# A change to a kernel

A Trainium2 kernel in raw Bass. Each change is traced through the code before it is run; then its result is given, and at the end why.

## The inputs

From the reference program:

~~~python
kernel_name = 'mk_early_fusion_embed_d1_tok_img768_r4_d04811'
~~~

The reference program's inputs, by name, type and shape:

~~~text
x: float32 [32, 3, 224, 224]
x_txt: int32 [32, 128]
itok_BS_0_4095: int32 [32, 128]
L0_tok_ln1_g: float32 [768]
L0_tok_ln1_b: float32 [768]
L0_tok_W_proj: float32 [768, 192]
L0_tok_b_proj: float32 [192]
L0_tok_ln2_g: float32 [192]
L0_tok_ln2_b: float32 [192]
L0_tok_pos_embedding: float32 [1, 197, 192]
L0_tok_cls_token: float32 [1, 1, 192]
L0_txt_token_has_int: float32 [50257]
L0_txt_token_signed_norm: float32 [50257]
L0_txt_token_log_norm: float32 [50257]
L0_txt_token_is_zero: float32 [50257]
L0_txt_token_is_one: float32 [50257]
L0_txt_token_is_pow2: float32 [50257]
L0_txt_var_family_onehot: float32 [1024, 64]
L0_txt_var_family_id: int32 [1024]
L0_txt_var_outer_norm: float32 [1024]
L0_txt_var_inner_norm: float32 [1024]
L0_txt_var_has_outer: float32 [1024]
L0_txt_var_has_inner: float32 [1024]
L0_txt_var_group_id: int32 [1024]
L0_txt_ln_g: float32 [85]
L0_txt_ln_b: float32 [85]
L0_txt_W1: float32 [85, 64]
L0_txt_b1: float32 [64]
L0_txt_W2: float32 [64, 192]
L0_txt_b2: float32 [192]
L0_txt_scale: float32 []
L0_attn_gamma: float32 [192]
L0_attn_W_in: float32 [384, 192]
L0_attn_b_in: float32 [384]
L0_attn_conv_w: float32 [384, 4]
L0_attn_A: float32 [384, 16]
L0_attn_Bp: float32 [384, 16]
L0_attn_C: float32 [384, 16]
L0_attn_W_out: float32 [192, 384]
L0_attn_b_out: float32 [192]
L0_ffn_Ws: float32 [192, 8]
L0_ffn_bs: float32 [8]
L0_ffn_W1: float32 [8, 192, 768]
L0_ffn_b1: float32 [8, 768]
L0_ffn_W2: float32 [8, 768, 192]
L0_ffn_b2: float32 [8, 192]
~~~

## The kernel

This version passes the check below. Parts that the changes do not touch are left out, as marked.

~~~python
from contextlib import ExitStack
import concourse.bass as bass
from concourse import mybir
F32 = mybir.dt.float32
I32 = mybir.dt.int32
ALU = mybir.AluOpType
ACT = mybir.ActivationFunctionType
AX = mybir.AxisListType
B = 32
D = 192
HD = D // 2
IMG, PATCH, CH = 224, 16, 3
# ... lines 13 to 45 left out
NB = 4
# ... lines 47 to 56 left out
def bank(nc, ctx, name, shape):
    t = ctx.enter_context(nc.psum_tensor(name, [128, 512], F32))
# ... lines 59 to 65 left out
def embed_images(nc, io, dr, keep):
    with ExitStack() as ctx:
        def sb(name, shape, dt=F32):
            return ctx.enter_context(nc.sbuf_tensor(name, shape, dt))
        def sem(name):
            return ctx.enter_context(nc.semaphore(name))
# ... lines 72 to 83 left out
        pos = sb("pos", [R, GRID, D])
        yg = keep["yg"]
        st = sb("st1", [R, GRID, 2, 6])
        mx = [sb(f"mx1{j}", [R, GRID]) for j in range(2)]
        ve = [sb(f"ve1{j}", [R, GRID]) for j in range(2)]
        dev = sb("dev1", [R, GRID, 4])
        d2 = sb("d21", [R, GRID])
        m2 = sb("m21", [R, GRID])
        rs = [sb(f"rs1{j}", [R, GRID]) for j in range(2)]
        nb = [sb(f"nb1{j}", [R, GRID]) for j in range(2)]
        sty = sb("sty", [R, GRID, 6])
        muy = sb("muy", [R, GRID])
        dfy = sb("dfy", [R, GRID])
        vey = sb("vey", [R, GRID])
        rsy = sb("rsy", [R, GRID])
        cls = sb("cls", [B, 2, D])
        cls_row = sb("cls_row", [B, HR])
        zrow = sb("zrow", [B, HALO * HR])
        idr = sb("idr", [B, 2, TXT], I32)
        idf = sb("idf", [B, 2, TXT])
        vt = sb("vt", [128, NVAR // 128, 70])
        vcol = sb("vcol", [128, 4, NVAR // 128])
        vint = sb("vint", [128, 2, NVAR // 128], I32)
        ps_t = [[bank(nc, ctx, f"ps_t{j}{k}", [128, 3, R]) for k in range(2)]
                for j in range(2)]
        ps_y = [bank(nc, ctx, f"ps_y{j}", [R, D]) for j in range(2)]
        ps_b = bank(nc, ctx, "ps_b", [R, D])
        ps_i = bank(nc, ctx, "ps_i", [TXT, 2, B])
        x_in = [[sem(f"x_in{j}{n}") for n in range(2)] for j in range(2)]
        w_in = sem("w_in")
        w_ready = sem("w_ready")
        x_std = sem("x_std")
        x_sqrt = sem("x_sqrt")
        x_rstd = sem("x_rstd")
        x_normed = sem("x_normed")
        turned = sem("turned")
        turned_out = sem("turned_out")
        projected = sem("projected")
        y_taken = sem("y_taken")
        bias_mm = sem("bias_mm")
        y_var = sem("y_var")
        y_sqrt = sem("y_sqrt")
        y_mid = sem("y_mid")
        y_scaled = sem("y_scaled")
        row_done = sem("row_done")
        tick = keep["tick"]
        y_out = keep["y_out"]
        assert NGRP == NY + 1
        pos_in = sem("pos_in")
        cls_ok = sem("cls_ok")
        step = sem("step1")
        const = sem("const1")
        ids = sem("token_ids")
        gath = keep["gathered"]
        tab = sem("var_tab")
        IDS_IN, IDS_FLOAT, IDS_TURNED, IDS_READY = 32, 33, 34, 36
# ... lines 140 to 146 stand in the diff
        bv = io["L0_tok_ln1_b"].rearrange("(n p c) -> p n c", p=128, c=CH)
        posv = io["L0_tok_pos_embedding"]
        h0 = dr["h0"]
        PIECES = ((0, 8), (8, GRID))
        W_LOADS = 6
        @block.sync
        def _(sp):
            def whole(g):
                for b in BORDER:
                    sp.dma_start(xg[g][b:R:GB, :, :].rearrange("r (c p) w -> r c (p w)", c=CH),
                                 xv[g * GB + b].rearrange("h c p w -> h c (p w)")).then_inc(x_in[g % 2][0], 16)
            whole(0)
            sp.dma_start(vt[:, :, 0:NF], io["L0_txt_var_family_onehot"].rearrange("(p j) f -> p j f", p=128)
                          ).then_inc(tab, 16)
            for n, name in enumerate(["var_outer_norm", "var_inner_norm", "var_has_outer", "var_has_inner"]):
                sp.dma_start(vcol[:, n, :], io["L0_txt_" + name].rearrange("(p j) -> p j", p=128)).then_inc(tab, 16)
            for n, name in enumerate(["var_family_id", "var_group_id"]):
                sp.dma_start(vint[:, n, :], io["L0_txt_" + name].rearrange("(p j) -> p j", p=128)).then_inc(tab, 16)
            for b in BORDER:
                sp.dma_start(pos[b:R:GB, :, :].rearrange("r w d -> r (w d)"),
                             posv[0, 1:1 + NIMG, :].rearrange("(h w) d -> h (w d)", w=GRID)).then_inc(pos_in, 16)
            sp.dma_start(cls[:, 0, :], posv[0, 0, :].partition_broadcast(B)).then_inc(pos_in, 16)
            sp.dma_start(cls[:, 1, :], io["L0_tok_cls_token"][0, 0, :].partition_broadcast(B)).then_inc(pos_in, 16)
            whole(1)
            sp.wait_ge(tab, TAB_MADE)
            sp.dma_start(dr["var_tab"].rearrange("(p j) f -> p (j f)", p=128), vt[:].rearrange("p j f -> p (j f)")
                          ).then_inc(tab, 16)
            tables.store(sp)
            for g in range(2, NGRP):
                for n, (lo, hi) in enumerate(PIECES):
                    sp.wait_ge(x_normed, GRID * (g - 2) + hi)
                    for b in BORDER:
                        for c in range(CH):
                            sp.dma_start(xg[g % 2][b:R:GB, c * PATCH:(c + 1) * PATCH,
                                                   lo * PATCH:hi * PATCH],
                                         xv[g * GB + b][:, c, :, lo * PATCH:hi * PATCH]).then_inc(x_in[g % 2][n], 16)
            for g in range(NGRP):
                for lo, hi in ((0, GRID),) if g + 1 < NGRP else ((0, CUT), (CUT, GRID)):
                    sp.wait_ge(row_done, GRID * g + hi)
                    for b in BORDER:
                        row = (g * GB + b) * LP + 1
                        sp.dma_start(h0[row:row + NIMG, :].rearrange("(h w) d -> h (w d)", w=GRID)[:, lo * HR:hi * HR],
                                     yg[g % NY][b:R:GB, lo:hi, :].rearrange("r w d -> r (w d)")
                                     ).then_inc(y_out[min(g, 1)], 16)
        @block.gpsimd
        def _(pool):
            pool.memset(keep["ident"][:], 0.0).then_inc(const, 1)
            pool.memset(keep["before"][:], 1.0).then_inc(const, 1)
            pool.memset(keep["shift"][:], 0.0).then_inc(const, 1)
            pool.memset(keep["ones"][:], 1.0).then_inc(const, 1)
            pool.wait_ge(const, 4)
            pool.affine_select(out=keep["ident"][:], in_=keep["ident"][:], compare_op=ALU.not_equal, fill=1.0,
                               base=0, pattern=[[-1, 128]], channel_multiplier=1).then_inc(const, 1)
            pool.affine_select(out=keep["before"][:], in_=keep["before"][:], compare_op=ALU.is_gt, fill=0.0,
                               base=0, pattern=[[1, 128]], channel_multiplier=-1).then_inc(const, 1)
            pool.affine_select(out=keep["shift"][:], in_=keep["shift"][:], compare_op=ALU.not_equal, fill=1.0,
# ... lines 203 to 218 left out
        @block.scalar
# ... lines 220 to 276 left out
        @block.tensor
# ... lines 278 to 312 left out
        @block.vector
# ... lines 314 to 476 left out
def embed_text(nc, io, dr, keep):
    with ExitStack() as ctx:
        def sb(name, shape, dt=F32):
            return ctx.enter_context(nc.sbuf_tensor(name, shape, dt))
        def sem(name):
            return ctx.enter_context(nc.semaphore(name))
# ... lines 483 to 489 left out
        ft = sb("ft", [128, B, FEAT])
        mo = sb("mo", [128, B, 4 * NF + 2])
        sel = sb("sel", [128, B, 2, NF])
        pk = sb("pk", [128, HB, 4 * NF])
        ps4 = sb("ps4", [128, B, 4])
        pc = sb("pc", [128, B, 2])
        io64 = sb("io64", [128, NF])
        tf = sb("tf", [128, B])
        ff = sb("ff", [128, B, 2])
        va = sb("va", [128, B])
        va2 = sb("va2", [128, B])
        tlv = sb("tlv", [128, B])
        shi = sb("shi", [128, 2, B])
        rc = sb("rc", [128, B])
        posn = sb("posn", [128, 1])
        st = sb("stt", [128, B, 6])
        ve = sb("vet", [128, B])
        mu = sb("mut", [128, B])
        df = sb("dft", [128, B])
        nz = sb("nzt", [128, B])
        xt = [sb(f"xtt{j}", [FEAT, 4, 128]) for j in range(2)]
        ht = [sb(f"htt{j}", [NF + 1, 4, 128]) for j in range(2)]
        ot = [sb(f"ott{j}", [128, 4, HR]) for j in range(4)]
        w1 = sb("w1t", [FEAT, NF])
        w2 = sb("w2t", [NF + 1, D])
        sc = sb("sct", [NF + 1, 1])
        lg = sb("lgt", [FEAT, 1])
        lb = sb("lbt", [FEAT, 1])
        bb = sb("bbt", [NF, 1])
        gam = sb("gam4", [HD, 2])
        win_row = sb("win_row", [128, E // 128, D])
        wout_row = sb("wout_row", [HD, 2, E])
        pp = [bank(nc, ctx, f"pp{j}", [128, 512]) for j in range(2)]
        pt = [bank(nc, ctx, f"pt{j}", [FEAT, 4, 128]) for j in range(2)]
        po = [bank(nc, ctx, f"po{j}", [128, 2, 256]) for j in range(2)]
        ph = [bank(nc, ctx, f"ph{j}", [128, 512]) for j in range(2)]
        w_in = sem("tw_in")
        iot = sem("iot")
        step = sem("step2")
        mo_ready = sem("mo_ready")
        summed = sem("summed")
        sum_taken = sem("sum_taken")
        ft_copied = sem("ft_copied")
        ft_std = sem("ft_std")
        ft_sqrt = sem("ft_sqrt")
        ft_scale = sem("ft_scale")
        ft_ready = sem("ft_ready")
        w2_ready = sem("w2_ready")
        turned = sem("t_turned")
        xt_ready = sem("t_xt")
        hid = sem("t_hid")
        ht_ready = sem("t_ht")
        outp = sem("t_outp")
        taken = sem("t_taken")
        rows_done = sem("t_rows")
        stored = [sem("t_st0"), sem("t_st1")]
# ... lines 546 to 552 stand in the diff
        def _(sp):
            sp.dma_start(w1[:], io[T + "W1"]).then_inc(w_in, 16)
            sp.dma_start(w2[0:NF, :], io[T + "W2"]).then_inc(w_in, 16)
            sp.dma_start(w2[NF:NF + 1, :], io[T + "b2"].unsqueeze(0)).then_inc(w_in, 16)
            sp.dma_start(sc[:], io[T + "scale"].partition_broadcast(NF + 1)).then_inc(w_in, 16)
            with nc.allow_non_contiguous_dma(reason="one value per partition"):
                sp.dma_start(lg[:], io[T + "ln_g"].unsqueeze(1)).then_inc(w_in, 16)
                sp.dma_start(lb[:], io[T + "ln_b"].unsqueeze(1)).then_inc(w_in, 16)
                sp.dma_start(bb[:], io[T + "b1"].unsqueeze(1)).then_inc(w_in, 16)
                sp.dma_start(gam[:], io["L0_attn_gamma"].rearrange("(k p) -> p k", p=HD)).then_inc(p_in, 16)
            sp.dma_start(win_row[:, :, :], io["L0_attn_W_in"].rearrange("(k p) d -> p k d", p=128)).then_inc(p_in, 16)
            sp.dma_start(wi[HD:HD + 1, 1, :], io["L0_attn_b_in"].unsqueeze(0)).then_inc(p_in, 16)
            for n in range(2):
                sp.dma_start(wout_row[:, n, :], io["L0_attn_W_out"][n * HD:(n + 1) * HD, :]).then_inc(p_in, 16)
            hv = dr["h0"].rearrange("(b t) d -> t b d", t=LP)
            for n in range(NG4):
                sp.wait_ge(rows_done, n + 1)
                if n >= 2:
                    sp.wait_ge(stored[n % 2], 16 * (n // 2))
                sp.dma_start(hv[1 + NIMG:L, 4 * n:4 * n + 4, :], ot[n % 4][:]).then_inc(stored[n % 2], 16)
            for j in range(2):
                sp.wait_ge(stored[j], 16 * (NG4 // 2))
            sp.wait_ge(keep["y_out"][0], 16 * GB)
            sp.wait_ge(keep["y_out"][1], 16 * GB * NGRP)
        @block.gpsimd
        def _(pool):
            pool.iota(io64[:], pattern=[[1, NF]], base=0, channel_multiplier=0,
                      allow_small_or_imprecise_dtypes=True).then_inc(iot, 1)
            pool.iota(posn[:], pattern=[[0, 1]], base=0, channel_multiplier=1,
                      allow_small_or_imprecise_dtypes=True).then_inc(iot, 1)
            pool.wait_ge(iot, 2)
            for j in range(2):
                pool.memset(ht[j][NF:NF + 1, :, :], 1.0).then_inc(iot, 1)
            pool.wait_ge(iot, 4)
        @block.vector
        def _(dve):
            done = [0]
            def link(ins):
                done[0] += 1
                ins.then_inc(step, 1)
                dve.wait_ge(step, done[0])
            tt, ts = dve.tensor_tensor, dve.tensor_scalar
            dve.tensor_copy(shi[:, 0, :], tk[:, :, 2])
            dve.tensor_copy(shi[:, 1, :], tk[:, :, 1]).then_inc(mo_ready, 1)
            ts(ff[:, :, :], vri[:, :, 68:70], 0.0, None, ALU.max)
            ts(va2[:, :], vri[:, :, 69], 0.0, None, ALU.is_gt)
            ts(tf[:, :], keep["tid"][:, :], 2.5, None, ALU.is_gt)
            link(ts(va[:, :], tk[:, :, 0], 0.0, None, ALU.is_gt))
            link(tt(va[:, :], va[:, :], tf[:, :], ALU.mult))
            link(tt(tlv[:, :], tk[:, :, 2], va[:, :], ALU.mult))
            def inputs(u):
                s = slice(u * HB, (u + 1) * HB)
                def bc(ap):
                    return ap.unsqueeze(2).to_broadcast([128, HB, NF])
                cols = io64[:, :].unsqueeze(1).to_broadcast([128, HB, NF])
                tt(sel[:, s, 0, :], vri[:, s, 68:69].to_broadcast([128, HB, NF]), cols, ALU.is_equal)
# ... lines 609 to 685 left out
        @block.scalar
# ... lines 687 to 735 left out
        @block.tensor
# ... lines 737 to 881 left out
           self.mex[:, :].unsqueeze(1).to_broadcast([EB, NBLK * NS, Q]), ALU.mult).then_inc(self.argument, 1)
        link(tt(t1[:], a, tap(3), ALU.mult))
        link(tt(lags[:, 0, :, :], abc[:, 1, :, :], abc[:, 2, :, :], ALU.mult))
        for j in (2, 1):
            link(tt(t1[:], t1[:], tap(j), ALU.add))
            link(tt(t1[:], t1[:], a, ALU.mult))
        link(tt(t1[:], t1[:], tap(0), ALU.add))
        link(tt(c2[:], t1[:], lags[:, 0, :, :], ALU.mult))
        for lag in (1, 2):
            link(tt(lags[:, lag, :, :], lags[:, lag - 1, :, :], a, ALU.mult))
        n = NS // 2
        while n:
            link(tt(lags[:, :, :, 0:n], lags[:, :, :, 0:n], lags[:, :, :, n:2 * n], ALU.add))
            n //= 2
        for lag in range(3):
            col = kr[:, :, HALO + Q - 1 - lag]
            link(tt(col, lags[:, lag, :, 0], cw[:, :, 3], ALU.mult))
            for j in range(1, lag + 1):
                link(tt(u3[:], lags[:, lag - j, :, 0], cw[:, :, 3 - j], ALU.mult))
                link(tt(col, col, u3[:], ALU.add))
        pool.wait_ge(self.powers, 1)
        link(tt(ex[:].rearrange("p k n q -> p (k n) q"), ex[:].rearrange("p k n q -> p (k n) q"),
                c2[:].rearrange("p k n -> p (k n)").unsqueeze(2).to_broadcast([EB, NBLK * NS, Q]), ALU.mult))
        n = NS // 2
        while n > 1:
            link(tt(ex[:, :, 0:n, :], ex[:, :, 0:n, :], ex[:, :, n:2 * n, :], ALU.add))
            n //= 2
        link(tt(kr[:, :, 0:Q], ex[:, :, 0, :], ex[:, :, 1, :], ALU.add))
        pool.sem_inc(self.done_k, 1)
def hold(eng, tick):
    eng.sem_inc(tick, 1)
def normalise_in(nc, io, dr, keep, xn):
    with ExitStack() as ctx:
        def sb(name, shape, dt=F32):
            return ctx.enter_context(nc.sbuf_tensor(name, shape, dt))
        def sem(name):
            return ctx.enter_context(nc.semaphore(name))
        TS = 8
        NS4 = Q // TS
        PARTS4 = ((0, 2), (2, 4), (4, 7), (7, NS4 + 1))
        h = sb("h4", [CB, Q, HR])
        st = h[:, :, D:HR]
        df = sb("df4", [CB, Q])
        vv = sb("vv4", [CB, 2, Q])
        zs = sb("zs4", [CB, Q])
        nz = sb("nz4", [CB, Q])
        z = [[sb(f"z4{j}{k}", [CB, 2, D]) for k in range(2)] for j in range(2)]
        pz = [[bank(nc, ctx, f"pz{j}{k}", [HD, 4, CB]) for k in range(2)] for j in range(2)]
        h_in = [sem(f"h_in{n}") for n in range(len(PARTS4))]
        step = sem("s4")
        var_ok = sem("var4")
        root = sem("root4")
        zs_ok = sem("zs4s")
        ready = [sem("z_ready0"), sem("z_ready1")]
        turned = [sem("z_turned0"), sem("z_turned1")]
        taken = [sem("z_taken0"), sem("z_taken1")]
# ... lines 938 to 944 stand in the diff
            return TS * lo, min(TS * hi, Q)
        def scatter_cols(t):
            full = xn[0:HD, :, :, :]
            return full[:, :, :, HALO:HALO + LP].rearrange("p k b (c t) -> p k b c t", c=NCHUNK)[:, :, :, :, bass.ds(t, 1)]
        def turned_token(j, k, i):
            return pz[j][k][:, 2 * i:2 * i + 2, :].rearrange("p k (b c) -> p k b c", c=NCHUNK).unsqueeze(4)
        def token(t):
            return h[:, bass.ds(t, 1), 0:D].rearrange("p a d -> p (a d)")
        @block.sync
        def _(sp):
            hv = dr["h0"].rearrange("(p t) d -> p t d", t=Q)
            for n in range(len(PARTS4)):
                lo, hi = tokens(n)
                sp.dma_start(h[:, lo:hi, :], hv[:, lo:hi, :]).then_inc(h_in[n], 16)
        @block.gpsimd
        def _(pool):
            pool.memset(xn[0:HD, :, :, 0:HALO], 0.0).then_inc(ones, 1)
# ... lines 962 to 967 stand in the diff
            tt, ts, stt = dve.tensor_tensor, dve.tensor_scalar, dve.scalar_tensor_tensor
            def link(ins):
                done[0] += 1
                ins.then_inc(step, 1)
                dve.wait_ge(step, done[0])
            def moments(n):
                lo, hi = tokens(n)
                link(dve.memset(zs[:, lo:hi], 0.0))
                tt(mu[:, lo:hi], st[:, lo:hi, 1], st[:, lo:hi, 4], ALU.add)
                tt(vv[:, 1, lo:hi], st[:, lo:hi, 2], st[:, lo:hi, 5], ALU.add)
                link(tt(df[:, lo:hi], st[:, lo:hi, 1], st[:, lo:hi, 4], ALU.subtract))
                ts(mu[:, lo:hi], mu[:, lo:hi], 0.5, None, ALU.mult)
                ts(vv[:, 1, lo:hi], vv[:, 1, lo:hi], 1.0 / D, None, ALU.mult)
                link(tt(df[:, lo:hi], df[:, lo:hi], df[:, lo:hi], ALU.mult))
                link(stt(out=vv[:, 1, lo:hi], in0=df[:, lo:hi], scalar=0.25, in1=vv[:, 1, lo:hi], op0=ALU.mult,
                         op1=ALU.add))
                ts(vv[:, 0, lo:hi], vv[:, 1, lo:hi], EPS, None, ALU.add).then_inc(var_ok, 1)
            def scales(n):
                lo, hi = tokens(n)
                s = zs[:, lo:hi]
                dve.wait_ge(root, n + 1)
                link(dve.reciprocal(rs[:, lo:hi], vv[:, 0, lo:hi]))
                link(tt(s, vv[:, 1, lo:hi], rs[:, lo:hi], ALU.mult))
                link(ts(s, s, 1e-6, None, ALU.add))
                link(dve.reciprocal(s, s))
                link(tt(s, s, rs[:, lo:hi], ALU.mult))
                stt(out=nz[:, lo:hi], in0=mu[:, lo:hi], scalar=-1.0, in1=s, op0=ALU.mult, op1=ALU.mult
                    ).then_inc(zs_ok, 1)
                dve.wait_ge(zs_ok, n + 1)
            def take(m, k):
                dve.wait_ge(turned[1], 2 * m + k + 1)
                hold(dve, tick_d)
                for i in range(2):
                    c = dve.tensor_copy(scatter_cols(TS * m + 4 * k + 2 + i), turned_token(1, k, i))
                c.then_inc(taken[1], 1)
            def make(m, k):
                for i in range(2):
                    t = TS * m + 4 * k + 2 + i
                    c = ts(z[1][k][:, i, :], token(t), zs[:, bass.ds(t, 1)], nz[:, bass.ds(t, 1)], ALU.mult, ALU.add)
                c.then_inc(ready[1], 1)
            def statistics(n):
                dve.wait_ge(h_in[n], 16)
                moments(n)
            statistics(0)
            scales(0)
            make(0, 0)
            make(0, 1)
            for n, (lo, hi) in enumerate(PARTS4):
                if n:
                    scales(n)
                more = n + 1 < len(PARTS4)
                if more:
                    statistics(n + 1)
                if hi > 1:
                    with dve.Fori(max(lo, 1), min(hi, NS4)) as m:
# ... lines 1023 to 1028 left out
        @block.scalar
# ... lines 1030 to 1059 left out
        @block.tensor
# ... lines 1061 to 1071 left out
                for k in range(2):
                    for j in range(2):
                        turn(m, j, k)
            turn(NS4, 0, 0)
XU = CB // 4
IU = EB // 4
TU = [4] * 10 + [3] * 14
UNITS = XU + IU + len(TU)
XHEAD = 8
NYT = 4
def unit_order(last):
    order = [("I", n) for n in range(IU)]
    if last:
        return order + [("T", n) for n in range(len(TU))]
    order += [("X", n) for n in range(XHEAD)]
    for n in range(len(TU)):
        order += [("T", n), ("X", XHEAD + n)]
    assert len(order) == UNITS and XHEAD + len(TU) == XU
    return order
def mix(nc, io, dr, keep, xn):
    with ExitStack() as ctx:
        def sb(name, shape, dt=F32):
            return ctx.enter_context(nc.sbuf_tensor(name, shape, dt))
        def sem(name):
            return ctx.enter_context(nc.semaphore(name))
        x = sb("x5", [W, EB, CB])
        y = sb("y5", [CB, Q, EB])
        gp = [sb(f"gp{j}", [96, GE * GPW + 32]) for j in range(3)]
        lg = [sb(f"lg{j}", [96, GE * NS]) for j in range(3)]
        sm = [sb(f"sm{j}", [CB, GE * NS]) for j in range(2)]
        ht = [sb(f"hs{j}", [128, B, NCHUNK]) for j in range(2)]
        rr = [sb(f"rr{j}", [128, Q]) for j in range(2)]
        bd = [sb(f"bd{j}", [128, GE, Q]) for j in range(2)]
        mc = sb("mc5", [128, NBLK * NG, GE])
        aq = sb("aq5", [128, NBLK * NG])
        yt = [sb(f"yt{j}", [EB, 4, CB]) for j in range(NYT)]
        pa = [bank(nc, ctx, f"pa{j}", [128, 4, 128]) for j in range(4)]
        pst = bank(nc, ctx, "pst", [128, B, NCHUNK])
        pb = [bank(nc, ctx, f"pb{j}", [128, 4, Q]) for j in range(2)]
        setup = sem("set5")
        aq_ok = sem("aq_ok")
        g_in = [sem(f"g_in{j}") for j in range(3)]
        p_ok = sem("p_ok")
        unit = sem("unit")
        free = [sem("free_act"), sem("free_dve")]
        s_ok = [sem("s_ok_act"), sem("s_ok_dve")]
        st_ok = sem("st_ok")
        h_ok = sem("h_ok")
        r_ok = sem("r_ok")
        bd_ok = sem("bd_ok")
        inter = sem("inter")
        added = sem("added")
        step = sem("s5")
        stored = [sem(f"yst{j}") for j in range(NYT)]
        tick = keep["tick"]
# ... lines 1127 to 1133 stand in the diff
        def cols(j, e):
            return gp[j][0:W, e * GPW:e * GPW + 128]
        @block.sync
        def _(sp):
            def load(k, g, done=None):
                j = g % 3
                if done is not None:
                    sp.wait_ge(unit, done)
                    hold(sp, tick_s)
                first = k * EB + g * GE
                src = bass.AP(tensor=dr["kd"].tensor, offset=first * KREV, ap=[[1, 96], [KREV, GE], [1, Q]])
                sp.dma_start(gp[j][:, 0:GE * GPW].rearrange("r (e q) -> r e q", q=GPW)[:, :, 0:Q], src
                             ).then_inc(g_in[j], 16)
                lamsrc = bass.AP(tensor=dr["lamd"].tensor, offset=first * NS, ap=[[0, 96], [1, GE * NS]])
                sp.dma_start(lg[j][:], lamsrc).then_inc(g_in[j], 16)
            def body(k, last):
                for g in range(3, NG):
                    load(k, g, start(k) + 2 * (g - 2))
                if not last:
                    for g in range(3):
                        load(k + 1, g, start(k) + 2 * (NG - 2 + g))
                for m, (kind, n) in enumerate(unit_order(last)):
                    if kind == "T":
                        t0 = sum(TU[:n])
                        sp.wait_ge(free[m % 2], start(k) // 2 + m // 2 + 3)
                        hold(sp, tick_s)
                        sp.dma_start(dr["yd"][bass.ds(k * EB, EB), t0 * CB:(t0 + TU[n]) * CB],
                                     yt[n % NYT][:, 0:TU[n], :].rearrange("e t c -> e (t c)")
                                     ).then_inc(stored[n % NYT], 16)
            for g in range(3):
                load(0, g)
            with sp.Fori(0, NBLK - 1) as k:
                body(k, False)
            body(NBLK - 1, True)
            for j in range(NYT):
                sp.wait_ge(stored[j], 16 * (NBLK * len(TU) // NYT + 1))
        @block.gpsimd
        def _(pool):
            for j in range(3):
                pool.memset(gp[j][:, GE * GPW:], 0.0).then_inc(setup, 1)
            for j in range(2):
                pool.memset(ht[j][:, :, 0], 0.0).then_inc(setup, 1)
            pool.tensor_tensor(mc[:], own[:, :].unsqueeze(1).to_broadcast([128, NBLK * NG, GE]),
                               c2c[:, :].unsqueeze(2).to_broadcast([128, NBLK * NG, GE]), ALU.mult).then_inc(setup, 1)
            pool.wait_ge(setup, 6)
            pool.sem_inc(inter, 4)
            with pool.Fori(0, NBLK) as k:
                for g in range(NG):
                    n = k * NG + g
                    pool.wait_ge(r_ok, n + 1)
                    hold(pool, tick_p)
                    pool.wait_ge(inter, 2 * n + 2)
                    hold(pool, tick_p)
                    pool.tensor_tensor(bd[g % 2][:], rr[g % 2][:, :].unsqueeze(1).to_broadcast([128, GE, Q]),
                                       mc[:, bass.ds(n, 1), :].rearrange("p a e -> p (a e)").unsqueeze(2)
# ... lines 1189 to 1209 left out
        @block.scalar
# ... lines 1211 to 1245 left out
        @block.vector
# ... lines 1247 to 1294 left out
        @block.tensor
# ... lines 1296 to 1367 left out
def project_route(nc, io, dr, keep, late):
    with ExitStack() as ctx:
        def sb(name, shape, dt=F32):
            return ctx.enter_context(nc.sbuf_tensor(name, shape, dt))
        def sem(name):
            return ctx.enter_context(nc.semaphore(name))
# ... lines 1374 to 1411 left out
        bm = sb("bm", [CB, CB])
        pad = sb("pad", [CB, Q])
        orow = sb("orow", [CB, Q], I32)
        orf = sb("orf", [CB, Q])
        pid = sb("pid", [CB, 1], I32)
        pint = sb("pint", [CB, 2], I32)
        pcol = sb("pcol", [CB, 4])
        xs0 = sb("xs06", [128, ROW])
        tint = sb("tint", [CB, NEX], I32)
        tiles = sb("tiles", [CB, NEX])
        tend = sb("tend", [CB, NEX])
        ei = sb("ei", [CB, NEX], I32)
        ef = sb("ef", [CB, NEX])
        tie = sb("tie", [1, NTILE])
        tsum = sb("tsum", [1, NTILE])
        tst = sb("tst", [1, NTILE])
        cmp_ = sb("cmp", [1, NTILE, NEX])
        po = [bank(nc, ctx, f"p6{j}", [CB, 2, 256]) for j in range(2)]
        pz = [bank(nc, ctx, f"pz6{j}", [HD, 4, CB]) for j in range(2)]
        pl = [bank(nc, ctx, f"pl{j}", [CB, TG, NEX]) for j in range(3)]
        pr_bank = bank(nc, ctx, "pr", [CB, 512])
        pr = pr_bank[:, 0:NEX * TG]
        pc = pr_bank[:, 0:NEX]
        pb1 = pr_bank[:, NEX * TG:NEX * TG + NEX * FC]
        y_in = [sem(f"y_in{j}") for j in range(PG)]
        w_in = sem("w6_in")
        iot = sem("iot6")
        xs_z = sem("xs_z")
        sc_ok = sem("sc_ok")
        tab_ok = sem("tab_ok")
        wsum = sem("wsum")
        hb_ok = sem("hb_ok")
        biased = sem("biased")
        out_ok = sem("out_ok")
        h_done = sem("h_done")
        tz = sem("tz")
        zt_ok = sem("zt_ok6")
        lg_ok = sem("lg_ok")
        var_ok = sem("var6")
        root = sem("root6")
        l_taken = sem("l_taken")
        d_ok = sem("d_ok")
        ex_ok = sem("ex_ok")
        oh_ok = sem("oh_ok")
        rank_ok = sem("rank_ok")
        rows_ok = sem("rows_ok")
        row_free = sem("row_free")
        step = sem("s6")
        fstep = sem("f6")
        cnt_in = sem("cnt_in")
        cnt_ok = sem("cnt_ok")
        tail_ok = sem("tail_ok")
        sent = keep["scattered"]
        emptied = sem("emptied")
        spared = sem("spared")
        tick = keep["tick"]
# ... lines 1468 to 1474 stand in the diff
            body(0, 0, True)
            with eng.Fori(0, NFULL // 3) as i:
                for a in range(1, 4):
                    body(3 * i + a, a % 3, False)
        def empty_rows(eng, experts):
            eng.wait_ge(xs_z, 2)
            eng.wait_ge(tail_ok, 1)
            for e in experts:
                first = eng.value_load(ei[0:1, e:e + 1], min_val=0, max_val=XROWS - 128)
                eng.dma_start(dr["xs"][bass.ds(first, 128), :], xs0[:]).then_inc(emptied, 16)
        @block.sync
        def _(sp):
            ydv = dr["yd"].rearrange("(k p) (t c) -> p k t c", p=128, c=CB)
            hv = dr["h0"].rearrange("(p t) d -> p t d", t=Q)
            w1v, w2v = io["L0_ffn_W1"], io["L0_ffn_W2"]
            def load(p, q):
                sp.wait_ge(h_done, p + 1)
                hold(sp, tick_s)
                sp.dma_start(yt[q][:], ydv[:, :, bass.ds(Q - 2 - 2 * p, 2), :]).then_inc(y_in[q], 16)
                sp.dma_start(hb[q][:], hv[:, bass.ds(2 * p, 2), 0:D]).then_inc(y_in[q], 16)
            sp.sem_inc(h_done, 4)
            def expert_weights(e):
                sp.dma_start(w1[:, bass.ds(e * WE, FF)],
                             w1v[bass.ds(e, 1), 0:KT, :].rearrange("e p f -> (e p) f")).then_inc(wl, 16)
                rest = w1v[bass.ds(e, 1), KT:D, :].rearrange("e p (i h f) -> (e p) i h f", h=2, f=128)
                for h in range(2):
                    sp.dma_start(w1[h * KR:(h + 1) * KR, bass.ds(e * WE + FF, FF // 2)]
                                 .rearrange("p (i f) -> p i f", f=128), rest[:, :, h, :]).then_inc(wl, 16)
                sp.dma_start(w2[:, :, bass.ds(e * D, D)],
                             w2v[bass.ds(e, 1), :, :].rearrange("e (k p) d -> p (e k) d", p=128)).then_inc(wl, 16)
            for q in range(PG):
                load(q, q)
            with sp.Fori(0, NEX) as e:
                for q in range(PG):
                    load(PG * e + PG + q, q)
                expert_weights(e)
            for g in range(NEX + 1, NFULL):
                for q in range(PG):
                    load(PG * g + q, q)
            load(NP - 1, 0)
            empty_rows(sp, range(NEX // 2))
            sp.wait_ge(emptied, 16 * NEX)
        @block.gpsimd
        def _(pool):
            pool.iota(pid[:], pattern=[[0, 1]], base=0, channel_multiplier=1).then_inc(iot, 1)
            fl = dict(allow_small_or_imprecise_dtypes=True)
            pool.iota(orf[:], pattern=[[1, Q]], base=0, channel_multiplier=Q, **fl).then_inc(iot, 1)
            pool.iota(tie[:], pattern=[[1, NTILE]], base=0, channel_multiplier=0, **fl).then_inc(iot, 1)
            pool.iota(w8[:], pattern=[[-1, NEX]], base=NEX, channel_multiplier=0, **fl).then_inc(iot, 1)
            pool.iota(ecap[:], pattern=[[CAP, NEX]], base=0, channel_multiplier=0, **fl).then_inc(iot, 1)
            pool.memset(xs0[:], 0.0).then_inc(xs_z, 1)
            pool.wait_ge(xs_z, 1)
            pool.memset(xs0[:, ROW - 1:ROW].bitcast(I32), FAR).then_inc(xs_z, 1)
            bound = pool.to_reg(NEX * CAP - 1)
            pool.sem_inc(row_free, 3)
# ... lines 1530 to 1545 left out
        @block.scalar
# ... lines 1547 to 1595 left out
        @block.tensor
        def _(pe):
            ident, ones = keep["ident"], keep["ones"]
# ... lines 1599 to 1621 left out
            def rank(g, n):
# ... lines 1623 to 1625 left out
                pe.matmul(pr[:, 0:NEX * n], ones[:], incb[:, 0:NEX * n], start=False, stop=True).then_inc(rank_ok, 1)
# ... lines 1627 to 1642 left out
            for k in range(2):
                pe.matmul(pc[0:HD, :], ones[0:HD, 0:HD], ws[:, k, :], start=(k == 0), stop=(k == 1))
# ... lines 1645 to 1658 left out
            pe.matmul(pc[:, :], ones[:], base[:], start=True, stop=True).then_inc(cnt_ok, 1)
        @block.vector
        def _(dve):
# ... lines 1662 to 1674 left out
            tt(bm[:], keep["before"][:], keep["ones"][:], ALU.subtract)
# ... lines 1676 to 1781 left out
            route3(NFULL - 1, F1, TG, TG * (NFULL - 1), c)
            c = Chain()
            route1(NFULL, F2, 2, stats(NFULL, F2, 0), c)
            route2(NFULL, F2, 2, TG * NFULL, mask2, c)
            route3(NFULL, F2, 2, TG * NFULL, c)
            dve.wait_ge(rows_ok, NFULL + 2)
            dve.sem_inc(cnt_in, 1)
            dve.wait_ge(cnt_ok, 1)
            ts(tint[:], pc[:, :], 127.0, None, ALU.add)
            link(tt(ef[:], pc[:, :], ecap[:], ALU.add))
            link(ts(tint[:], tint[:], 7, None, ALU.arith_shift_right))
            dve.tensor_copy(ei[:], ef[:]).then_inc(tail_ok, 1)
            link(dve.tensor_copy(tiles[:], tint[:]))
            link(dve.tensor_tensor_scan(tend[:], keep["ones"][:, 0:NEX], tiles[:], 0.0, ALU.mult, ALU.add))
            ends = tend[0:1, :].unsqueeze(1).to_broadcast([1, NTILE, NEX])
            link(tt(cmp_[:], tie[:, :].unsqueeze(2).to_broadcast([1, NTILE, NEX]), ends, ALU.is_ge))
            link(dve.tensor_reduce(tsum[:], cmp_[:], AX.X, ALU.add))
            link(tt(cmp_[:], cmp_[:], ends, ALU.mult))
            link(dve.tensor_reduce(tst[:], cmp_[:], AX.X, ALU.max))
            ts(late["te"][:], tsum[:], float(NEX - 1), None, ALU.min)
            link(tt(tst[:], tie[:], tst[:], ALU.subtract))
            link(ts(tsum[:], tsum[:], float(CAP), None, ALU.mult))
            link(stt(out=late["tb"][:], in0=tst[:], scalar=128.0, in1=tsum[:], op0=ALU.mult, op1=ALU.add))
def experts(nc, io, dr, keep, late, out):
    with ExitStack() as ctx:
        def sb(name, shape, dt=F32):
            return ctx.enter_context(nc.sbuf_tensor(name, shape, dt))
        def sem(name):
            return ctx.enter_context(nc.semaphore(name))
        w1, w2, b1, b2, te = late["w1"], late["w2"], late["b1"], late["b2"], late["te"]
        xr = [sb(f"xr{j}", [128, ROW]) for j in range(NB)]
        z = [sb(f"z7{j}", [128, D + KR]) for j in range(NB)]
        zt = [sb(f"zt7{j}", [128, 2, 128]) for j in range(NB)]
        wc = [sb(f"wc{j}", [128, WE]) for j in range(NB)]
        w2c = [sb(f"w2c{j}", [128, FC, D]) for j in range(2)]
        bc = [sb(f"bc{j}", [128, FC]) for j in range(NB)]
        ht = [sb(f"ht7{j}", [128, FC, 128]) for j in range(NB)]
        ob = [sb(f"ob{j}", [128, D]) for j in range(NB)]
        yb = [sb(f"yb{j}", [128, D]) for j in range(NB)]
        oi = [sb(f"oi{j}", [128, 1], I32) for j in range(NB)]
        pz = ctx.enter_context(nc.psum_tensor("pz7", [128, 2, 512], F32))[:, :, 0:D - KR].rearrange(
            "p h (k t) -> p h k t", k=2)
        ph = [bank(nc, ctx, f"ph7{c}", [128, 2, 128]) for c in range(4)]
        py = [bank(nc, ctx, f"py7{h}", [128, D]) for h in range(2)]
        x_in = [sem(f"x7_in{j}") for j in range(NB)]
        z_ok = sem("z7_ok")
        turned = sem("t7")
        zt_ok = sem("zt7_ok")
        hid = sem("hid7")
        act_ok = sem("act7")
        wc_ok = sem("wc_ok")
        y_ok = sem("y7_ok")
        y_b = sem("y7_b")
        o_ok = sem("o7_ok")
        sent = keep["outputs_sent"]
        tick = keep["tick"]
# ... lines 1838 to 1844 stand in the diff
        def steps(eng, body, tail=1):
            for i in range(HEAD):
                body(i, i % NB, i // NB)
            with eng.Fori(0, (N - HEAD - tail) // NB) as p:
                for j in range(HEAD, HEAD + NB):
                    body(NB * p + j, j % NB, p + j // NB)
            for i in range(N - tail, N):
                body(i, i % NB, i // NB)
        @block.sync
        def _(sp):
            def load(i, j, use):
                first = sp.value_load(late["tb"][0:1, bass.ds(i, 1)], min_val=0, max_val=XROWS - 128)
                sp.wait_ge(o_ok, i + 1)
                hold(sp, tick_s)
                sp.dma_start(xr[j][:], dr["xs"][bass.ds(first, 128), :]).then_inc(x_in[j], 16)
            sp.sem_inc(o_ok, NB)
            steps(sp, load)
        @block.gpsimd
        def _(pool):
            bound = pool.to_reg(B * L - 1)
            def send(i, j, use):
                pool.wait_ge(o_ok, i + NB + 1)
                hold(pool, tickp)
                pool.indirect_dma_start(out, bass.IndirectOffsetOnAxis(ap=oi[j][:, 0:1], axis=0), ob[j][:], None,
                                        bounds_check=bound, oob_is_err=False).then_inc(sent[j], 16)
            steps(pool, send)
            for j in range(NB):
                pool.wait_ge(sent[j], 16 * len(range(j, N, NB)))
        @block.scalar
        def _(act):
            def take(i, j):
                act.wait_ge(turned, 2 * i + 6)
                act.wait_ge(hid, 10 * i + 10)
                act.activation(zt[j][:, :, :].rearrange("p k (h t) -> p h k t", h=2), pz[:, :, :, :], ACT.Copy
                               ).then_inc(zt_ok, 1)
            def body(i, j, use):
                ex = act.value_load(te[0:1, bass.ds(i, 1)], min_val=0, max_val=NEX - 1)
                act.wait_ge(y_ok, 2 * i + 2)
                hold(act, tick)
                act.copy(w2c[j % 2][:], w2[:, :, bass.ds(ex * D, D)]).then_inc(act_ok, 1)
                for chunks, ready in (((0, 1), 28), ((4, 5), 28), ((2, 3), 30)):
                    if chunks[0] == 4 and (not isinstance(i, int) or i < N - 1):
                        take(i + 1, (j + 1) % NB)
                    act.wait_ge(hid, 10 * i + ready)
                    for c in chunks:
                        act.activation(ht[j][:, c, :], ph[c % 4][:, c // 4, :], ACT.Gelu, bias=bc[j][:, c:c + 1]
                                       ).then_inc(act_ok, 1)
            act.activation(ht[0][:, 0, 0:1], keep["ident"][:, 0:1], ACT.Gelu)
            act.sem_inc(hid, 20)
            act.wait_ge(keep["wl"], WLOADS)
            take(0, 0)
            steps(act, body)
        @block.vector
        def _(dve):
            def normal(i, j, use):
                dve.wait_ge(x_in[j], 16 * (use + 1))
# ... lines 1901 to 1938 left out
        @block.tensor
# ... lines 1940 to 2001 left out
def build(nc, io, out):
# ... lines 2003 to 2007 left out
    with ExitStack() as ctx:
        def sb(name, shape, dt=F32):
            return ctx.enter_context(nc.sbuf_tensor(name, shape, dt))
        keep = {"ident": sb("ident", [128, 128]), "before": sb("before", [128, 128]), "ones": sb("ones", [128, 128]),
# ... lines 2012 to 2015 left out
                "wl": ctx.enter_context(nc.semaphore("expert_weights_in")),
                "tick": ctx.enter_context(nc.semaphore("tick")), "tick_s": ctx.enter_context(nc.semaphore("tick_s")),
                "tick_p": ctx.enter_context(nc.semaphore("tick_p")), "tick_d": ctx.enter_context(nc.semaphore("tick_d")),
                "gathered": ctx.enter_context(nc.semaphore("gathered")),
                "scattered": ctx.enter_context(nc.semaphore("scattered")),
                "outputs_sent": [ctx.enter_context(nc.semaphore(f"outputs_sent{j}")) for j in range(NB)]}
        with ExitStack() as early:
            def esb(name, shape, dt=F32):
                return early.enter_context(nc.sbuf_tensor(name, shape, dt))
            keep |= {"shift": esb("shift", [128, 128]), "tk": esb("tk", [128, B * 6]), "vr": esb("vr", [128, B * 70]),
                     "tid": esb("tid", [128, B], I32), "vid": esb("vid", [128, B], I32),
                     "yg": [esb(f"yg{j}", [GP_ROWS, GRID, HR]) for j in range(NY)],
                     "y_out": [early.enter_context(nc.semaphore(name)) for name in ("y_out_first", "y_out_rest")]}
            embed_images(nc, io, dr, keep)
            embed_text(nc, io, dr, keep)
        with nc.sbuf_tensor("xn", [HD + 1, 2, B, HALO + LP], F32) as xn:
# ... lines 2032 to 2056 left out
~~~

## The check

Each version is built for the chip and then run in the instruction-level simulator with its race detector on. The run must end, and the outputs must be finite and agree with the reference within bounds. A version can fail by a data race, a semaphore race, a deadlock, NaN or inf, wrong values, a read of memory that it has not written, or a refusal by the build. The simulator fills memory that was never written with NaN and refuses most reads of bytes that still belong to an earlier tile.

## Change 1, to the kernel above

~~~diff
--- before.py
+++ after.py
@@ -140,7 +140,7 @@
         COLS_IN, TAB_MADE, TAB_STORED = 16 * 7, 16 * 7 + 2, 16 * 8 + 2
         misc = sem("misc")
         tables = MixerTables(nc, io, dr, keep, sb, sem)
-        block = ctx.enter_context(nc.Block())
+        block = ctx.enter_context(nc.Block(no_gpsimd_drain=True))
         xv = io["x"].rearrange("b c (h p) w -> b h c p w", p=PATCH)
         wv = io["L0_tok_W_proj"].rearrange("(n p c) d -> p n (c d)", p=128, c=CH)
         gv = io["L0_tok_ln1_g"].rearrange("(n p c) -> p n c", p=128, c=CH)
@@ -546,7 +546,7 @@
         p_in = sem("p_in")
         p_turned = sem("p_turned")
         p_taken = sem("p_taken")
-        block = ctx.enter_context(nc.Block())
+        block = ctx.enter_context(nc.Block(no_gpsimd_drain=True))
         T = "L0_txt_"
         wi, wo = keep["wi"], keep["wo"]
         @block.sync
@@ -938,7 +938,7 @@
         ones = sem("ones4")
         tick = keep["tick"]
         tick_d = keep["tick_d"]
-        block = ctx.enter_context(nc.Block())
+        block = ctx.enter_context(nc.Block(no_gpsimd_drain=True))
         mu, rs = keep["mu"], keep["rs"]
         def tokens(n):
             lo, hi = PARTS4[n]
@@ -962,6 +962,7 @@
             pool.wait_ge(ones, 1)
             pool.memset(xn[HD:HD + 1, 1, :, HALO:], 1.0).then_inc(ones, 1)
             pool.memset(xn[HD:HD + 1, 1, :, 0:HALO], 0.0).then_inc(ones, 1)
+            pool.wait_ge(ones, 3)
         @block.vector
         def _(dve):
             done = [0]
@@ -1127,7 +1128,7 @@
         tick_p = keep["tick_p"]
         tick_s = keep["tick_s"]
         tick_d = keep["tick_d"]
-        block = ctx.enter_context(nc.Block())
+        block = ctx.enter_context(nc.Block(no_gpsimd_drain=True))
         own, lamc, c2c, texp, sexp = (keep[k] for k in ("own", "lamc", "c2c", "texp", "sexp"))
         def start(k):
             return k * UNITS + XU
@@ -1468,7 +1469,7 @@
         tick_s = keep["tick_s"]
         tick_p = keep["tick_p"]
         wl = keep["wl"]
-        block = ctx.enter_context(nc.Block())
+        block = ctx.enter_context(nc.Block(no_gpsimd_drain=True))
         mu, rs = keep["mu"], keep["rs"]
         w1, w2, b1, b2 = late["w1"], late["w2"], late["b1"], late["b2"]
         def groups(eng, body):
@@ -1838,7 +1839,7 @@
         tickp = keep["tick_p"]
         tick_d = keep["tick_d"]
         tick_s = keep["tick_s"]
-        block = ctx.enter_context(nc.Block())
+        block = ctx.enter_context(nc.Block(no_gpsimd_drain=True))
         N = NTILE
         HEAD = NB + (N - 1) % NB + NB * ((N - 1) % NB == 0)
         assert (N - HEAD - 1) % NB == 0
~~~

### Trace

1. The diff, hunk by hunk.
 - Hunk 1: the `embed_images` block becomes `nc.Block(no_gpsimd_drain=True)`. The printed gpsimd work touches `keep["ident"]`, `before`, `shift`, `ones` and semaphore `const`; `gath` is `keep["gathered"]`.
 - Hunk 2: the same flag for `embed_text`: `io64`, `posn`, `ht[0..1]`, semaphore `iot`.
 - Hunk 3: the same flag for `normalise_in`: `xn`, semaphore `ones` ("ones4").
 - Hunk 4: `pool.wait_ge(ones, 3)` is added as the last gpsimd instruction there.
 - Hunk 5: the same flag for `mix`: `gp`, `ht`, `mc`, `bd`; semaphores `setup`, `inter`, `r_ok`, `tick_p`.
 - Hunk 6: the same flag for `project_route`: `pid`, `orf`, `tie`, `w8`, `ecap`, `xs0`; `iot`, `xs_z`, `row_free`.
 - Hunk 7: the same flag for `experts`: `oi`, `ob`, `sent[j]`.
 No tile, shape, bank or tag changes.

2. What the flag can take away. By its name, the gpsimd engine is no longer drained at the end of the block. The Trainium skill's PSUM page says that a drain waits for the engine to go fully idle, while a sequencer-only increment can fire with prior engine work still in flight. So for each block the question is whether any gpsimd engine instruction or DMA can still run, or still owe an increment, once gpsimd reaches the block's end. The work is safe if gpsimd waits for its completion, or if another engine waits for it before that engine's own end, given that the engines still meet at the end. The printed code does not show how the block ends; the flag names gpsimd only.

3. `embed_text`. Two iotas each do `.then_inc(iot, 1)`, then `pool.wait_ge(iot, 2)`. Two memsets of `ht[j][NF:NF + 1, :, :]` give 3 and 4, then `pool.wait_ge(iot, 4)`. Four increments, four awaited, nothing after them. The whole printed gpsimd body is closed by `pool.wait_ge(iot, 4)`.

4. `normalise_in`. The first memset on partitions 0 to HD-1 raises `ones` to 1 and `pool.wait_ge(ones, 1)` passes. The two memsets of partition HD, columns `HALO:` and `0:HALO`, raise it to 2 and 3. Without a later wait, these two writes into `xn` could be in flight when the next phase reads `xn`, and their increments could land after the semaphore is given back. `pool.wait_ge(ones, 3)` needs both: only three increments of `ones` are printed, so 3 is reached only when every memset is complete. Can it hang? The memsets wait on nothing further, so no. Could it be met by different increments? At 3 of 3 none is optional. The name `ones` here is the local `ones = sem("ones4")`, not `keep["ones"]`. `xn` itself comes from `build` and is written under the same name. The hunk is sound.

5. `mix`. Setup: three memsets of `gp`, two of `ht`, one `tensor_tensor` into `mc`, six increments, then `pool.wait_ge(setup, 6)`. That closes setup. In the loop, n = k * NG + g. First trip n = 0: `wait_ge(r_ok, 1)`, `wait_ge(inter, 2)`, met by `pool.sem_inc(inter, 4)`; then bd[0] is written. At n = 2 the wait is `inter` >= 6, past the preset 4, so it follows a use of bd[0]. The last trip is n = NBLK * NG - 1, writing bd[(NG - 1) % 2]; is that write finished by the block's end? `bd` is [128, GE, Q] with a `bd_ok` semaphore, the operand of the `pb` matmuls. A consumer that waits for the last `bd_ok` makes the write complete before the consumer ends. The remainder of the pool statement and the tensor body (lines 1189 to 1209 and 1296 to 1367) are left out, so this rests on the semaphore names alone. `hold(pool, tick_p)` increments a semaphore from `keep`, which lives through all phases; no wait on it is printed.

6. `project_route`. `xs0` memset gives `xs_z` 1, `pool.wait_ge(xs_z, 1)`, then the `FAR` column gives 2; `empty_rows` has `eng.wait_ge(xs_z, 2)`, and `sync` runs it, so both are complete before `sync` ends. The DMAs of `empty_rows` from both callers are covered by `sp.wait_ge(emptied, 16 * NEX)`: NEX DMAs at 16 each, and the full count means that all data has landed. The five iotas raise `iot` to 5; the waits on it are in left-out code. `tie` and `ecap` are read by the vector tail, so they need a wait there already, as one engine reading another's output. The row scatters use `sent = keep["scattered"]`; `experts` reads `dr["xs"]` after only `o_ok`, preset with `sp.sem_inc(o_ok, NB)`. So the scatters must be awaited inside `project_route`. Lines 1530 to 1545 hide where.

7. Would a scatter or gather have been covered by the old drain alone? A DMA is complete when its semaphore has the full count, and SDMA engines run apart from gpsimd, as the Trainium skill's DMA page states. So with the flag the code needs semaphore waits, or an explicit gpsimd drain, for its DMAs. What builder code did beyond an engine drain is not visible; this stays a residual risk.

8. `embed_images`. Four memsets, `pool.wait_ge(const, 4)`, then `affine_select`s incrementing `const` further. `ident` and `shift` feed the tensor engine; `before` is first read visibly in `project_route` by `tt(bm[:], keep["before"][:], ...)`. Could its select still be running at the block's end? The rest of the gpsimd body is left out. If the table code runs on gpsimd after it, its `link` chain waits step by step and ends with `pool.sem_inc(self.done_k, 1)` after a completed chain. That chain orders later work, and the eight cores each take instructions in order, so the earlier selects are unlikely to be late in time. The lines cannot decide it.

9. The same block's gathers: `embed_text`'s vector body starts with `dve.tensor_copy(shi[:, 0, :], tk[:, :, 2])` and no wait on `gathered`. So `tk` must be complete at the end of `embed_images`. By step 7 that needs a wait on `gath`, or an explicit gpsimd drain, inside the first block, in the left-out part.

10. `experts`. `send` issues one indirect DMA per tile, slot j, 16 each. The end is `pool.wait_ge(sent[j], 16 * len(range(j, N, NB)))` for every j in 0 to 3, the exact total of each slot. No other gpsimd engine work is printed in this block. The outputs are therefore in DRAM before gpsimd leaves. Closed.

11. Weighing. The flag removes completion order only for unawaited gpsimd work. The fully printed bodies (`embed_text`, `normalise_in`, `experts`) all finish with waits equal to their totals, and the only one that lacked it gets `pool.wait_ge(ones, 3)`. The riskiest place in print is the last pair of `xn` memsets, closed by that line. In the partly hidden blocks, a late increment or a late write of `before`, `bd` or an iota would be a race first; nothing printed shows one. No new operand, space or wait that could block appears. Forecast: it should pass, with a data race as the leading alternative.

Verdict before the run: it passes the check (chance of passing: 77 in 100).

### Result

The version passed the check. It also gave the right result on a Trainium2 chip.

## Why change 1 passed

A near version failed with a data race:

~~~text
RaceCondition: Serialization hazard (Pool instruction with Q7 core 0 writing SBUF partitions 96-111 then Pool instruction with Q7 core 6 writing SBUF partitions 96-111): the earlier instruction is Pool instruction #127 and engine Pool is only synchronized with Pool instructions through #125 when the current instruction issues; two Q7 cores both reading, or both writing, the same 16 SBUF partitions at the same time can corrupt data and hang the Pool engine (seen on trn2 hardware). Make the Pool engine wait for the earlier instruction's completion before it issues the current one.
Earlier instruction:
[cut]
~~~

From that version to this one:

~~~diff
--- before.py
+++ after.py
@@ -963,4 +963,5 @@
             pool.memset(xn[HD:HD + 1, 1, :, HALO:], 1.0).then_inc(ones, 1)
             pool.memset(xn[HD:HD + 1, 1, :, 0:HALO], 0.0).then_inc(ones, 1)
+            pool.wait_ge(ones, 3)
         @block.vector
         def _(dve):
~~~

The weakest place is the end of gpsimd's work in `normalise_in`. With `HD = D // 2` = 96, the last two memsets write `xn[HD:HD + 1, ...]`, starting at partition 96, so Q7 core 0 writes there. A later Pool instruction starting at partition 0 and reaching past 96 gives partitions 96-111 to core 6.

The near version differs only by lacking `pool.wait_ge(ones, 3)`. Its message says Pool instruction #127 (core 0) is followed by one with core 6 writing partitions 96-111, with Pool synchronized only through #125. That fits `pool.wait_ge(ones, 1)` covering #125, the first memset, and leaving the two partition-96 memsets open.

The second instruction is cut from the message. Likely it is `pool.memset(ht[j][:, :, 0], 0.0)` in `mix`, on 128 partitions; the `gp` memsets cover 96 and never use core 6. Lines of `build` between the phases are left out.

`ones` gets exactly three increments, so the wait needs every memset complete. Before the change, the block's default gpsimd drain presumably separated the two.

The Trainium skill's GPSIMD page agrees that consecutive Pool instructions are no barrier between cores. The chip run of this version was also right.

The trace in hindsight. The forecast was right. Step 4 decided it: three increments of `ones`, and `pool.wait_ge(ones, 3)` needs all three. Its stated danger, a next-phase read of `xn` or a late increment, is not what the near run reported; that was two Pool writes by different cores to partitions 96-111, which no step considered. 

Step 5 for the end of `bd`, step 6 for the `iot` waits, the second `empty_rows` caller and the scatters, step 8 for `before`, and step 9 for the gathers all rested on left-out lines or guesses. The pass shows that the checker found no race in them, without showing which lines order them.

To carry over. When the gpsimd drain at a block's end is removed, check that Pool, or another engine before the engines meet at the block's end, waits for Pool's last compute instructions, above all where one starts at a nonzero partition and a later Pool instruction covers the same 16 partitions from start 0 with another core.
